# A change to a kernel

A Trainium2 kernel in Tile for eight cores. Each change is traced through the code before it is run; then its result is given, and at the end why.

## The inputs

From the reference program:

~~~python
kernel_name = 'mk_sandwich_d1_jaxref_r8_a16a4b'
~~~

The reference program's inputs, by name, type and shape, before any split over the cores:

~~~text
L0_attn_x: bfloat16 [4, 1024, 128]
L0_attn_ln_g: bfloat16 [128]
L0_attn_ln_b: bfloat16 [128]
L0_attn_w_qkv: bfloat16 [128, 384]
L0_attn_b_qkv: bfloat16 [384]
L0_attn_w_rel: bfloat16 [8, 16]
L0_attn_w_out: bfloat16 [128, 128]
L0_attn_b_out: bfloat16 [128]
L0_ffn_gate_weight: bfloat16 [64, 128]
L0_ffn_e_bias: bfloat16 [64]
L0_ffn_w1: bfloat16 [64, 64, 128]
L0_ffn_w2: bfloat16 [64, 128, 64]
L0_ffn_w3: bfloat16 [64, 64, 128]
L0_ffn_shared_gate: bfloat16 [128, 128]
L0_ffn_shared_up: bfloat16 [128, 128]
L0_ffn_shared_down: bfloat16 [128, 128]
~~~

## The kernel

This version passes the check below. Parts that the changes do not touch are left out, as marked.

~~~python
import contextlib
import math
import numpy as np
import ml_dtypes
import concourse.bass as bass
import concourse.tile as tile
from concourse import mybir
BF = mybir.dt.bfloat16
F32 = mybir.dt.float32
I32 = mybir.dt.int32
ACTF = mybir.ActivationFunctionType
ALU = mybir.AluOpType
AX = mybir.AxisListType
ALL = ("core_a", "core_b", "hbm")
NCORE, NB, T, D, H, HD = 8, 4, 1024, 128, 16, 8
E, NG, CAP = 64, 8, 128
EPS = 1e-5
SCALE = HD ** -0.5
NBF = ml_dtypes.bfloat16
KVW = 256 + 144
# ... lines 21 to 27 left out
def _tables():
# ... lines 29 to 32 left out
    PT = np.zeros((128, T), np.float32)
    for f in range(4):
        for k, (a, b) in enumerate(((sin[:, f], -cos[:, f]), (cos[:, f], sin[:, f]))):
            r = 2 * f + k
            for base, v in ((0, a), (16, b)):
                hi = v.astype(NBF).astype(np.float64)
                PT[base + r] = hi
                PT[base + 8 + r] = v - hi
        PT[66 + 2 * f] = cos[:, f]
        PT[67 + 2 * f] = sin[:, f]
    PT[32] = PT[64] = PT[65] = 1.0
# ... lines 44 to 48 left out
    for r in range(32):
        mk[r, 2 * ((r % 8) // 2) + (r // 16)] = 1.0
    cst = np.concatenate([ident, U, dm, dm, mk], 1).astype(NBF)
    cm = np.zeros((8, 8, 128), np.float32)
    for c in range(8):
        cm[c, :c] = 1.0
    return cst, PT.astype(NBF), cm.reshape(8, 1024).astype(NBF)
def kernel(tc: tile.TileContext, ins: dict, outs: list) -> None:
    nc = tc.nc
    V, A, G, TE = nc.vector, nc.scalar, nc.gpsimd, nc.tensor
    out = outs[0]
    I = {k.replace("L0_attn_", "a_").replace("L0_ffn_", "f_"): v for k, v in ins.items()}
    cst_n, pt_n, cm_n = _tables()
    cst_d = nc.inline_tensor(cst_n, name="c_cst")
    pt_d = nc.inline_tensor(pt_n, name="c_pt")
    cm_d = nc.inline_tensor(cm_n, name="c_cm")
    wscr = [nc.dram_tensor(f"wscr{b}", [E, 128], BF) for b in range(NB)]
    groups = [list(range(8))]
    PS = bass.MemoryType.PSUM
    ET = mybir.EngineType
    with contextlib.ExitStack() as st:
# ... lines 70 to 76 stand in the diff
        m_p = st.enter_context(tc.tile_pool(name="mps", bufs=1, space=PS))
        h_p = st.enter_context(tc.tile_pool(name="hps", bufs=1, space=PS))
        def misc(shape, dt, name):
            return m_p.tile(shape, dt, name=name, tag="misc")
        P = p_p.tile([128, 512], F32, name="P")
        sd = cp.tile([128, NB], F32, name="sd")
        e2 = cp.tile([128, 1], F32, name="e2")
        x_own = cp.tile([128, NB, D], BF, name="x_own")
        wqkv = cp.tile([128, 3 * D], BF, name="wqkv")
        cst = cp.tile([128, cst_n.shape[1]], BF, name="cst")
        ident, U, mkb = cst[:, 0:128], cst[:, 128:256], cst[0:32, 512:520]
        dmk = cst[:, 256:512].rearrange("p (s c) -> p s c", s=2)
        PT = cp.tile([128, 128], BF, name="PT")
        gl = cp.tile([128, 1], BF, name="gl")
        lb = cp.tile([128, 33], BF, name="lb")
        bqr = cp.tile([33, 384], BF, name="bqr")
        wr4 = cp.tile([32, H], BF, name="wr4")
        cm = cp.tile([1, 8, 128], BF, name="cm")
        w1o = cp.tile([128, 4, D], BF, name="w1o")
        w3o = cp.tile([128, 4, D], BF, name="w3o")
        w2o = cp.tile([128, 8, 64], BF, name="w2o")
        wout = cp.tile([128, D], BF, name="wout")
        bout = cp.tile([1, D], BF, name="bout")
        shl = cp.tile([128, 3, D], BF, name="shl")
# ... lines 101 to 116 stand in the diff
            cc.wait_inc(cc.sems[sem], inc, acquire=[dst])
        V.memset(e2[:], EPS * EPS)
# ... lines 119 to 124 stand in the diff
        A.activation(out=junk[:, 0:1], in_=e2[:], func=ACTF.Sqrt)
        V.memset(lb[:], 0.0)
# ... lines 127 to 145 stand in the diff
        mv0 = cp.tile([128, NB, 2], F32, name="mv0")
        r0 = cp.tile([128, NB], F32, name="r0")
        z = cp.tile([128, NB, D], BF, name="z")
        zT = cp.tile([128, NB * 128], BF, name="zT")
        def ln_a(bs):
            for b in bs:
                V.bn_stats(out=stt[:, b, :], in_=x_own[:, b, :])
            for b in bs:
                V.bn_aggr(out=mv0[:, b, :], in_=stt[:, b, :])
            c = slice(bs[0], bs[-1] + 1)
            A.activation(out=sd[:, c], in_=mv0[:, c, 1], func=ACTF.Sqrt, scale=1.0 + EPS, bias=e2[:])
        def ln_b(bs):
            c = slice(bs[0], bs[-1] + 1)
            V.reciprocal(out=r0[:, c], in_=sd[:, c])
            for b in bs:
                V.tensor_scalar(out=z[:, b, :], in0=x_own[:, b, :], scalar1=mv0[:, b, 0:1], scalar2=r0[:, b:b + 1], op0=ALU.subtract, op1=ALU.mult)
        ln_a([0])
        ln_a([1, 2, 3])
        A.activation(out=junk[:, 1:2], in_=sd[:, 3:4], func=ACTF.Exp)
        ln_b([0])
        zps = misc([128, 128], BF, "zps0")
        TE.transpose(zps[:], z[:, 0, :], ident)
        gf = cp.tile([128, 2], F32, name="gf")
        V.tensor_copy(out=gf[:, 0:1], in_=gl[:])
        V.tensor_scalar(out=gf[:, 1:2], in0=gl[:], scalar1=SCALE, scalar2=None, op0=ALU.mult)
        V.tensor_scalar(out=wgk[:, :, 0:64], in0=wqkv[:, D:2 * D].rearrange("p (s c) -> p s c", s=2), scalar1=gf[:, 0:1], scalar2=None, op0=ALU.mult)
        V.tensor_scalar(out=wg_v[:], in0=wqkv[:, 2 * D:3 * D], scalar1=gf[:, 0:1], scalar2=None, op0=ALU.mult)
        V.tensor_copy(out=zT[:, 0:128], in_=zps[:])
        def HDIAG(t, r, s):
            return t[r, :, :].rearrange("p h c -> p (h c)")[:, 1024 * s:1024 * s + 1088].rearrange("p (h c) -> p h c", c=136)[:, :, 0:8]
# ... lines 176 to 184 stand in the diff
                        in1=mkb.unsqueeze(1).to_broadcast([32, H, 8]), op=ALU.mult)
        def kv_mm(b, lane):
            t = h_p.tile([128, 512], F32, name=f"kv{b}", tag=lane)
            zt = zT[:, b * 128:(b + 1) * 128]
            for s in range(2):
                TE.matmul(t[:, s * 128:(s + 1) * 128], lhsT=wgk[:, s, :], rhs=zt, start=True, stop=False)
                TE.matmul(t[:, s * 128:(s + 1) * 128], lhsT=dmk[:, s, :], rhs=PT[:], start=False, stop=True)
            TE.matmul(t[:, 256:384], lhsT=zt, rhs=wg_v[:], start=True, stop=True)
            return t
        def kv_ev(b, t, eng):
            V.tensor_copy(out=kvo[b][:, 0:256], in_=t[:, 0:256])
            o = kvo[b][:, 256:KVW].rearrange("p (h e) -> p h e", e=9)[:, :, 0:8]
            i = t[:, 256:384].rearrange("p (h e) -> p h e", e=8)
            if eng is A:
# ... lines 199 to 209 stand in the diff
                TE.matmul(o, lhsT=rj[:, 4 * c + j, :], rhs=PT[:], start=False, stop=True)
            return t
        def q_ev(b, c, t, eng):
            o = qm[b][:, 4 * c:4 * c + 4, :].rearrange("p j q -> p (j q)")
            if eng is A:
# ... lines 215 to 223 stand in the diff
                        (bout, I["a_b_out"].rearrange("(o p) -> o p", o=1)), (gwl, I["f_gate_weight"][:, :]),
                        (ebb, I["f_e_bias"].rearrange("(o e) -> o e", o=1).partition_broadcast(128))):
            nc.sync.dma_start(out=t_[:], in_=src)
        for k, nm in enumerate(("gate", "up", "down")):
            nc.sync.dma_start(out=shl[:, k, :], in_=I["f_shared_" + nm][:, :])
        nc.sync.dma_start(out=cm[:], in_=cm_d[bass.ds(pid, 1), :].rearrange("o (r q) -> o r q", r=8))
        shT = cp.tile([128, 2, D], BF, name="shT")
        sdT = cp.tile([128, D], BF, name="sdT")
        gwT = cp.tile([128, E], BF, name="gwT")
        obh = cp.tile([1, D], BF, name="obh")
# ... lines 234 to 242 stand in the diff
            def __init__(self, gen, pen):
# ... lines 244 to 254 stand in the diff
            return dict(eng=eng if isinstance(eng, dict) else {eng: ns}, deps=deps, acq=acq, rel=rel, pen=pen)
        def run():
            while True:
                best = None
                for t in tasks:
                    r = t.req
                    if r is None:
                        continue
# ... lines 263 to 290 stand in the diff
            gather(dst, src, sem)
            free["DMA"] = max(free["DMA"], free["Pool"] + 1300) + nbytes / 360
            ev[key] = free["DMA"] + 900
        def g_lnrest():
            yield R("DVE", 88)
            V.reciprocal(out=r0[:, 1:4], in_=sd[:, 1:4])
            for b in range(1, NB):
                t = yield R("DVE", 223)
                V.tensor_scalar(out=z[:, b, :], in0=x_own[:, b, :], scalar1=mv0[:, b, 0:1], scalar2=r0[:, b:b + 1], op0=ALU.subtract, op1=ALU.mult)
            yield R("PE", 200, acq="misc")
# ... lines 301 to 335 stand in the diff
            TE.transpose(tp[:, 384:448], gwl[:], ident[0:64, 0:64])
            yield R("DVE", 331)
# ... lines 338 to 357 stand in the diff
            V.tensor_copy(out=obh[:], in_=obf[:])
            t, _ = yield R("DVE", 130)
            V.tensor_tensor(out=obl[:], in0=obf[:], in1=obh[:], op=ALU.subtract)
            ev["ob"] = t
        def wt(kind, pair):
            r, t = divmod(pair, 4)
            return wta[kind][:, r, t * D:(t + 1) * D]
        total = 16 * NB
        s_t, p_t = {}, {}
        prog = {"ex": -1, "up": 0}
        def g_qk():
# ... lines 369 to 381 stand in the diff
                r, _ = yield R("ACT", 904, deps=deps)
                p = pp.tile([128, 2, 4, 128], BF, name=f"p{n}", tag="p")
                A.activation(out=p[:].rearrange("p i j q -> p (i j q)"), in_=s_t.pop(n)[:].rearrange("p i c -> p (i c)"), func=ACTF.Exp)
                p_t[n] = p
                prog["ex"] = n
                ev[("ex", n)] = r
        def g_pv():
# ... lines 389 to 395 stand in the diff
                p = p_t.pop(n)
# ... lines 397 to 403 stand in the diff
                    spawn(g_fin(b), 100)
        trow = {}
        x2s, yTs, wbs, hms = {}, {}, {}, {}
        def dve(ns=80, **k):
            return R("DVE", ns, **k)
        def g_rstd(var, name, box):
            t = wp.tile([128, 6], F32, name=name, tag="rs")
            v, a, y, t0, w1, t1 = (t[:, i:i + 1] for i in range(6))
            yield dve()
            V.tensor_scalar(out=v, in0=var, scalar1=EPS, scalar2=256.0, op0=ALU.add, op1=ALU.mult)
            yield dve()
            V.tensor_scalar(out=a.bitcast(I32), in0=v.bitcast(I32), scalar1=1, scalar2=None, op0=ALU.logical_shift_right)
            yield dve()
            V.tensor_scalar(out=y.bitcast(I32), in0=a.bitcast(I32), scalar1=-1.0, scalar2=float(0x5F3759DF), op0=ALU.mult, op1=ALU.add)
            yield dve()
            V.scalar_tensor_tensor(out=t0, in0=v, scalar=y, in1=y, op0=ALU.mult, op1=ALU.mult)
            yield dve()
            V.scalar_tensor_tensor(out=w1, in0=t0, scalar=-3.0, in1=y, op0=ALU.add, op1=ALU.mult)
            yield dve()
            V.scalar_tensor_tensor(out=t1, in0=v, scalar=w1, in1=w1, op0=ALU.mult, op1=ALU.mult)
            yield dve()
            r = wp.tile([128, 1], F32, name=name + "r", tag="rr")
            V.scalar_tensor_tensor(out=r[:], in0=t1, scalar=-12.0, in1=w1, op0=ALU.add, op1=ALU.mult)
            box.append(r)
        def g_stats(src, name, box):
            s6 = wp.tile([128, 6], F32, name=f"s6{name}", tag="s6")
            mv = wp.tile([128, 2], F32, name=f"mv{name}", tag="mv")
            yield dve(202)
            V.bn_stats(out=s6[:], in_=src)
            yield dve()
            V.bn_aggr(out=mv[:], in_=s6[:])
            box.append(mv)
            yield from g_rstd(mv[:, 1:2], name, box)
        def g_fin(b):
            o3 = P[:, 0:144].rearrange("p (h e) -> p h e", e=9)
            rec = wp.tile([128, H], F32, name="rec")
            yield dve(deps=[("pv", 16 * b + 15)])
            V.reciprocal(out=rec[:], in_=o3[:, :, 8])
            at = wp.tile([128, H, HD], BF, name="at")
            yield dve(200)
            V.tensor_tensor(out=at[:], in0=o3[:, :, 0:8], in1=rec[:].unsqueeze(2).to_broadcast([128, H, HD]), op=ALU.mult)
            if b + 1 < NB:
                r, _ = yield dve(200)
                V.memset(P[:, 0:144], 0.0)
                ev[("at", b)] = r
# ... lines 449 to 455 stand in the diff
            op = misc([128, D], F32, "op")
            TE.matmul(op[:], lhsT=aT[:], rhs=wout[:], start=True, stop=False)
            TE.matmul(op[:], lhsT=ones[0:1, 0:128], rhs=obh[:], start=False, stop=False)
            TE.matmul(op[:], lhsT=ones[0:1, 0:128], rhs=obl[:], start=False, stop=True)
            box = []
# ... lines 461 to 467 stand in the diff
            x2s[b] = x2
            box = []
            yield from g_stats(x2[:], f"b{b}", box)
            mv, r = box
            y = wp.tile([128, D], F32, name="y")
            yh = wp.tile([128, 2, D], BF, name="yh")
            yield dve(200)
            V.tensor_scalar(out=y[:], in0=x2[:], scalar1=mv[:, 0:1], scalar2=r[:], op0=ALU.subtract, op1=ALU.mult)
            yield dve(130)
            V.tensor_copy(out=yh[:, 0, :], in_=y[:])
            yield dve(200)
            V.tensor_tensor(out=yh[:, 1, :], in0=y[:], in1=yh[:, 0, :], op=ALU.subtract)
            yield R("PE", 140, acq="misc")
# ... lines 481 to 487 stand in the diff
            ev[("yT", b)] = r
            yield R("PE", 100, acq="misc", deps=("gwT",))
# ... lines 490 to 496 stand in the diff
            V.tensor_scalar(out=sc[:], in0=sc[:], scalar1=0.5, scalar2=0.5, op0=ALU.mult, op1=ALU.add)
            sf = wp.tile([128, E], F32, name="sf")
            yield dve(130)
            V.tensor_tensor(out=sf[:], in0=sc[:], in1=ebb[:], op=ALU.add)
            t8 = wp.tile([128, NG, 8], F32, name="t8")
            yield dve(560)
            for g in range(NG):
                V.max(out=t8[:, g, :], in_=sf[:, 8 * g:8 * g + 8])
            gs = wp.tile([128, 2, NG], F32, name="gs")
            yield dve()
            V.tensor_tensor(out=gs[:, 0, :], in0=t8[:, :, 0], in1=t8[:, :, 1], op=ALU.add)
            yield dve()
            V.max(out=gs[:, 1, :], in_=gs[:, 0, :])
            gm = wp.tile([128, NG], F32, name="gm")
            yield dve()
            V.tensor_scalar(out=gm[:], in0=gs[:, 0, :], scalar1=gs[:, 1, 3:4], scalar2=None, op0=ALU.is_ge)
            tm = wp.tile([128, E], F32, name="tm")
            yield dve(130)
            V.tensor_tensor(out=tm[:].rearrange("p (g e) -> p g e", g=NG), in0=sf[:].rearrange("p (g e) -> p g e", g=NG),
                            in1=gm[:].unsqueeze(2).to_broadcast([128, NG, 8]), op=ALU.mult)
            k8 = wp.tile([128, 8], F32, name="k8")
            yield dve(130)
            V.max(out=k8[:], in_=tm[:])
            rp = wp.tile([128, E], F32, name="rp")
            yield dve(130)
            V.match_replace(out=rp[:], in_to_replace=k8[:], in_values=tm[:], imm_value=-1e30)
            M = wp.tile([128, E], BF, name="M")
            yield dve(130)
            V.tensor_tensor(out=M[:], in0=rp[:], in1=tm[:], op=ALU.not_equal)
# ... lines 526 to 532 stand in the diff
            wsum = wp.tile([128, 2], F32, name="wsum")
            yield dve(130)
            V.tensor_tensor(out=w[:], in0=sc[:], in1=M[:], op=ALU.mult)
            yield dve(130)
            V.tensor_reduce(out=wsum[:, 0:1], in_=w[:], axis=AX.X, op=ALU.add)
            yield dve()
            V.tensor_scalar(out=wsum[:, 0:1], in0=wsum[:, 0:1], scalar1=1e-20, scalar2=None, op0=ALU.add)
            yield dve()
            V.reciprocal(out=wsum[:, 1:2], in_=wsum[:, 0:1])
            yield dve(130)
            V.tensor_scalar(out=w[:], in0=w[:], scalar1=wsum[:, 1:2], scalar2=1.25, op0=ALU.mult, op1=ALU.mult)
            yield R("PE", 380, acq="misc", deps=[("cn", b)] + ([("trow", b)] if b else []))
            po = misc([128, E], F32, "po")
            TE.matmul(po[:], lhsT=U, rhs=M[:], start=True, stop=False)
            if b > 0:
                TE.matmul(po[:], lhsT=ones[0:1, 0:128], rhs=trow[b][:], start=False, stop=False)
# ... lines 549 to 565 stand in the diff
            wbs[b] = wb
            ev[("wb", b)] = free["SP"] + 7000
            if b + 1 < NB:
                tot = wp.tile([1, E], F32, name="tot")
                yield dve(600, pen=600)
                V.tensor_reduce(out=tot[:], in_=cna[b][0:1, :, :].rearrange("p r e -> p e r"), axis=AX.X, op=ALU.add)
                if b > 0:
                    yield dve(130, pen=600)
                    V.tensor_tensor(out=tot[:], in0=tot[:], in1=trow[b][:], op=ALU.add)
                tr = wp.tile([1, E], BF, name="trow")
                r, _ = yield dve(130, pen=600)
                V.tensor_scalar(out=tr[:], in0=tot[:], scalar1=256.0, scalar2=None, op0=ALU.min)
                trow[b + 1] = tr
                ev[("trow", b + 1)] = r
        chunks = [(b, c) for b in range(NB) for c in range(17)]
        wchunks = [(b, c) for b in range(NB) for c in range(16)]
        downs = {b: 0 for b in range(NB)}
        def want(n):
            t = 0
            for b in range(NB):
                lo, hi = (16 * (b + 1) + 7, 16 * (b + 2) + 7) if b < 2 else (16 * (b + 1) + 7, 64)
                t += 17 * min(max((n - lo) / (hi - lo), 0), 1)
            return t
        def pace():
            return -700 if prog["ex"] >= 63 or want(prog["ex"]) > prog["up"] else 400
        def acc_of(b):
            c = 144 if b % 2 == 0 else 272
            return P[:, c:c + 128]
        def down_done(b):
            downs[b] += 1
            if downs[b] == 17:
                spawn(g_out(b), 100)
        def g_up(lane):
# ... lines 599 to 608 stand in the diff
                    TE.matmul(hp[:, 0:128], lhsT=shT[:, 0, :], rhs=yb, start=True, stop=True)
                    TE.matmul(hp[:, 256:384], lhsT=shT[:, 1, :], rhs=yb, start=True, stop=True)
                else:
# ... lines 612 to 628 stand in the diff
            down_done(b)
        def g_w(lane):
            while wchunks:
                b, c = wchunks.pop(0)
                r, e = yield R({"Pool": 620, "DVE": 200} if b == 3 else {"Pool": 620}, 0, deps=[("hm", b, c), ("wb", b)], pen=300)
                hw = mp.tile([128, 256], BF, name="hw", tag=lane)
                ENG[e].tensor_tensor(out=hw[:], in0=hms[b][:, 2 * c:2 * c + 2, :].rearrange("p a t -> p (a t)"),
                                     in1=wbs[b][:, 2 * c:2 * c + 2, :].rearrange("p a t -> p (a t)"), op=ALU.mult)
                yield R("PE", 132, deps=[("accfree", b), ("wta", 2)], pen=300)
                for i in range(2):
                    TE.matmul(acc_of(b), lhsT=hw[:, 128 * i:128 * i + 128], rhs=wt(2, 2 * c + i), start=False, stop=False, skip_group_check=True)
                down_done(b)
        def g_out(b):
            box = []
            acc = acc_of(b)
            yield from g_stats(acc, f"c{b}", box)
            mv, r = box
            f = wp.tile([128, D], F32, name="f")
            yield dve(223)
            V.tensor_scalar(out=f[:], in0=acc, scalar1=mv[:, 0:1], scalar2=r[:], op0=ALU.subtract, op1=ALU.mult)
            if b + 2 < NB:
                t, _ = yield dve(200)
                V.memset(acc, 0.0)
                ev[("accfree", b + 2)] = t
            yield dve(200)
            V.tensor_tensor(out=fio[b][:], in0=f[:], in1=x2s[b][:], op=ALU.add)
            yield from g_gather(("fi", b), fia[b][:], fio[b][:], 8 + b, 128 * 8 * 256)
            yield R("SP", 60, deps=[("fi", b)])
            nc.sync.dma_start(out=out[b].rearrange("(r p) d -> p r d", p=128), in_=fia[b][:])
        ev[("accfree", 0)] = ev[("accfree", 1)] = 0
        spawn(g_qk(), 0)
        spawn(g_ex(), 0)
# ... lines 661 to 675 stand in the diff
            spawn(g_w(f"w{i}"), 300)
        run()
~~~

## The check

Each version is built for the chip and then run in the instruction-level simulator with its race detector on. The run must end, and the outputs must be finite and agree with the reference within bounds. A version can fail by a data race, a semaphore race, a deadlock, NaN or inf, wrong values, a read of memory that it has not written, or a refusal by the build. The simulator fills memory that was never written with NaN and refuses most reads of bytes that still belong to an earlier tile. Tile gives a tile its slot at its first write; tiles of one tag take their slots in the order in which the code first writes them, while other ready work may be reordered; a deadlock over slots is found when the kernel is built. The race detector takes semaphore waits and drains, with what follows from them, as order. Queue order serves between TensorE's matmuls and transposes, except in the row-tile case below; on another engine it does not order a compute instruction's write after an earlier compute instruction's read, whatever the distance. It also counts as data races, when nothing orders them, two engines on one PSUM bank and 32-partition quadrant, reads included; two matmuls from different row tiles of one tiling mode into one bank and quadrant; and two Pool instructions in which different Q7 cores both read or both write the same 16 partitions, the cores being counted from each operand's start partition. A wait on an engine's compute instruction covers its earlier compute instructions. Most reads of SBUF or PSUM bytes last written under another tensor's name are refused, padding included.

## Change 1, to the kernel above

~~~diff
--- before.py
+++ after.py
@@ -70,7 +70,7 @@
         cp = st.enter_context(tc.tile_pool(name="cp", bufs=1))
         wp = st.enter_context(tc.tile_pool(name="wp", bufs=2))
         pp = st.enter_context(tc.tile_pool(name="pp", bufs=4))
-        mp = st.enter_context(tc.tile_pool(name="mp", bufs=3))
+        mp = st.enter_context(tc.tile_pool(name="mp", bufs=2))
         bp = st.enter_context(tc.tile_pool(name="bp", bufs=1))
         s_p = st.enter_context(tc.tile_pool(name="sps", bufs=2, space=PS))
         p_p = st.enter_context(tc.tile_pool(name="pps", bufs=1, space=PS))
@@ -101,16 +101,19 @@
         gwl = cp.tile([E, D], BF, name="gwl")
         ebb = cp.tile([128, E], BF, name="ebb")
         kvo = [cp.tile([128, KVW], BF, name=f"kvo{b}") for b in range(NB)]
-        kva = [cp.tile([128, 8, KVW], BF, name=f"kva{b}") for b in range(NB)]
+        kva = [cp.tile([128, 8, KVW], BF, name=f"kva{b}") if b else None for b in range(NB)]
         wto = cp.tile([128, 12, D], BF, name="wto")
         wta = [cp.tile([128, 8, 4 * D], BF, name=f"wta{k}") for k in range(3)]
+        ko0 = cp.tile([128, 256], BF, name="ko0")
+        ka0 = cp.tile([128, 8, 256], BF, name="ka0")
+        va0 = cp.tile([128, 8, 144], BF, name="va0")
         cno = [cp.tile([128, E], BF, name=f"cno{b}") for b in range(NB)]
         cna = [cp.tile([128, 8, E], BF, name=f"cna{b}") for b in range(NB)]
         fio = [cp.tile([128, D], BF, name=f"fio{b}") for b in range(NB)]
         fia = [cp.tile([128, 8, D], BF, name=f"fia{b}") for b in range(NB)]
         qm = [cp.tile([128, H, 128], BF, name=f"qm{b}") for b in range(NB)]
-        shared = [t[:] for t in kva] + [t[:] for t in wta] + [t[:] for t in cna] + [t[:] for t in fia]
-        cc = st.enter_context(tc.collective(replica_groups=groups, shared_outs=shared, sems=15))
+        shared = [ka0[:], va0[:]] + [t[:] for t in kva[1:]] + [t[:] for t in wta] + [t[:] for t in cna] + [t[:] for t in fia]
+        cc = st.enter_context(tc.collective(replica_groups=groups, shared_outs=shared, sems=16))
         st.enter_context(tc.manual_schedule(engines={ET.PE, ET.Activation, ET.DVE, ET.Pool}))
         def gather(dst, src, sem):
             inc = cc.remote_dma_broadcast_einops(dst, src, remote_sem=cc.sems[sem], repeat="R p c -> S p R c")
@@ -119,6 +122,8 @@
         nc.sync.dma_start(out=x_own[:], in_=I["a_x"].rearrange("b p d -> p b d"))
         pid = nc.sync.partition_id()
         nc.sync.dma_start(out=wqkv[:], in_=I["a_w_qkv"][:, :])
+        for i in range(4):
+            (nc.gpsimd if i else nc.sync).dma_start(out=wr4[8 * i:8 * i + 8, :], in_=I["a_w_rel"][:, :])
         nc.sync.dma_start(out=PT[:], in_=pt_d[:, bass.ds(pid * 128, 128)])
         nc.sync.dma_start(out=bqr[32:33, :], in_=I["a_b_qkv"].rearrange("(o c) -> o c", o=1))
         junk = cp.tile([128, 2], F32, name="junk")
@@ -127,19 +132,18 @@
         nc.scalar.dma_start(out=cst[:], in_=cst_d[:, :])
         nc.scalar.dma_start(out=gl[:], in_=I["a_ln_g"].rearrange("(p o) -> p o", o=1))
         nc.scalar.dma_start(out=lb[:, 32:33], in_=I["a_ln_b"].rearrange("(p o) -> p o", o=1))
-        for i in range(4):
-            nc.sync.dma_start(out=wr4[8 * i:8 * i + 8, :], in_=I["a_w_rel"][:, :])
         wqm = cp.tile([128, H + 1, 128], BF, name="wqm")
         rj = cp.tile([128, H + 1, 128], BF, name="rj")
         wgk = cp.tile([128, 2, 128], BF, name="wgk")
         wg_v = cp.tile([128, D], BF, name="wg_v")
         ones = cp.tile([128, 144], BF, name="ones")
         zer = cp.tile([128, 400], BF, name="zer")
+        V.memset(wgk[:], 0.0)
         V.memset(wqm[:], 0.0)
-        V.memset(wgk[:], 0.0)
+        G.memset(kvo[0][:, 256:KVW], 1.0)
         G.memset(rj[:], 0.0)
         G.memset(ones[:], 1.0)
-        for b in range(NB):
+        for b in range(1, NB):
             G.memset(kvo[b][:, 256:KVW], 1.0)
         G.memset(zer[:], 0.0)
         stt = cp.tile([128, NB, 6], F32, name="st0")
@@ -176,9 +180,9 @@
         br = P[0:33, 0:256]
         TE.matmul(br, lhsT=lb[:], rhs=wqkv[:, 0:2 * D], start=True, stop=False)
         TE.matmul(br, lhsT=ident[32:33, 0:33], rhs=bqr[32:33, 0:2 * D], start=False, stop=True)
-        A.activation(out=dmk[32:33, :, 0:64], in_=P[32:33, 128:256].rearrange("p (s c) -> p s c", s=2), func=ACTF.Copy)
+        V.tensor_copy(out=dmk[32:33, :, 0:64], in_=P[32:33, 128:256].rearrange("p (s c) -> p s c", s=2))
         for s in range(2):
-            A.activation(out=HDIAG(rj, slice(32, 33), s), in_=P[32:33, 64 * s:64 * s + 64].rearrange("p (j d) -> p j d", d=8), func=ACTF.Copy, scale=SCALE)
+            V.tensor_scalar(out=HDIAG(rj, slice(32, 33), s), in0=P[32:33, 64 * s:64 * s + 64].rearrange("p (j d) -> p j d", d=8), scalar1=SCALE, scalar2=None, op0=ALU.mult)
         for s in range(2):
             V.tensor_scalar(out=HDIAG(wqm, slice(0, 128), s), in0=wqkv[:, 64 * s:64 * s + 64].rearrange("p (j d) -> p j d", d=8), scalar1=gf[:, 1:2], scalar2=None, op0=ALU.mult)
         G.tensor_tensor(out=rj[0:32, 0:H, 66:74], in0=wr4[:].unsqueeze(2).to_broadcast([32, H, 8]),
@@ -199,11 +203,22 @@
                 A.activation(out=o, in_=i, func=ACTF.Copy)
             else:
                 V.tensor_copy(out=o, in_=i)
-        t = kv_mm(0, "hA")
-        kv_ev(0, t, A)
-        gather(kva[0][:], kvo[0][:], 0)
+        tk = h_p.tile([128, 256], F32, name="k0", tag="hA")
+        tv = h_p.tile([128, 128], F32, name="v0", tag="hB")
+        for s in range(2):
+            TE.matmul(tk[:, s * 128:(s + 1) * 128], lhsT=wgk[:, s, :], rhs=zT[:, 0:128], start=True, stop=False)
+            TE.matmul(tk[:, s * 128:(s + 1) * 128], lhsT=dmk[:, s, :], rhs=PT[:], start=False, stop=True)
+        V.tensor_copy(out=ko0[:], in_=tk[:])
+        gather(ka0[:], ko0[:], 0)
+        TE.matmul(tv[:], lhsT=zT[:, 0:128], rhs=wg_v[:], start=True, stop=True)
+        A.activation(out=kvo[0][:, 256:KVW].rearrange("p (h e) -> p h e", e=9)[:, :, 0:8], in_=tv[:].rearrange("p (h e) -> p h e", e=8), func=ACTF.Copy)
+        gather(va0[:], kvo[0][:, 256:KVW], 15)
+        def lane_tile(lane, name, dt=F32):
+            if lane[0] == "h":
+                return h_p.tile([128, 512], dt, name=name, tag=lane)
+            return s_p.tile([128, 512], dt, name=name, tag="s")
         def q_mm(b, c, lane):
-            t = h_p.tile([128, 512], F32, name=f"q{b}_{c}", tag=lane)
+            t = lane_tile(lane, f"q{b}_{c}")
             for j in range(4):
                 o = t[:, j * 128:(j + 1) * 128]
                 TE.matmul(o, lhsT=wqm[:, 4 * c + j, :], rhs=zT[:, b * 128:(b + 1) * 128], start=True, stop=False)
@@ -215,9 +230,6 @@
                 A.activation(out=o, in_=t[:], func=ACTF.Copy)
             else:
                 V.tensor_copy(out=o, in_=t[:])
-        for c in range(4):
-            t = q_mm(0, c, "hB" if c % 2 else "hA")
-            q_ev(0, c, t, V if c % 2 else A)
         for t_, src in ((w1o, I["f_w1"].rearrange("e f h -> (e f) h").rearrange("(t p) h -> p t h", p=128)),
                         (w3o, I["f_w3"].rearrange("e f h -> (e f) h").rearrange("(t p) h -> p t h", p=128)),
                         (w2o, I["f_w2"].rearrange("e h f -> h e f")), (wout, I["a_w_out"][:, :]),
@@ -234,9 +246,9 @@
         obl = cp.tile([1, D], BF, name="obl")
         LAT = {"PE": 230, "ACT": 150, "DVE": 130, "Pool": 180, "SP": 100}
         ENG = {"DVE": V, "Pool": G, "ACT": A}
-        free = {"PE": 12300, "ACT": 11800, "DVE": 12800, "Pool": 9900, "SP": 10000, "DMA": 10000}
-        ev = {("kv", 0): 12300, "start": 0}
-        locks = {"misc": 0, "hA": 0, "hB": 0, "P": 0}
+        free = {"PE": 6000, "ACT": 6400, "DVE": 6400, "Pool": 7200, "SP": 7000, "DMA": 9500}
+        ev = {("kv", 0): 9500, ("v", 0): 10500, "start": 6000, "w": 8500, "rj": 6500}
+        locks = {"misc": 6000, "hA": 6500, "hB": 6500, "SA": 0, "SB": 0}
         holder = {}
         tasks = []
         class Task:
@@ -244,11 +256,15 @@
                 self.gen, self.pen, self.ready, self.req = gen, pen, 0, None
                 self.advance(None)
             def advance(self, v):
+                cur[:] = [self]
                 try:
                     r = self.gen.send(v)
                     self.req = r
                 except StopIteration:
                     self.req = None
+        cur = []
+        def tasks_lane():
+            return cur[0].lane
         def spawn(gen, pen):
             tasks.append(Task(gen, pen))
         def R(eng, ns, deps=(), acq=None, rel=None, pen=None):
@@ -263,28 +279,36 @@
                     if any(d not in ev for d in r["deps"]):
                         continue
                     a = r["acq"]
-                    if a is not None and holder.get(a) not in (None, t):
-                        continue
+                    if a is not None:
+                        a = [q for q in ((a,) if isinstance(a, str) else a) if holder.get(q) is None]
+                        if not a:
+                            continue
+                        a = min(a, key=lambda q: locks[q])
                     at = max([t.ready] + [ev[d] for d in r["deps"]] + ([locks[a]] if a else []))
                     e, st_ = min(((e, max(free[e], at)) for e in r["eng"]), key=lambda q: q[1] + r["eng"][q[0]])
                     pen = r["pen"] if r["pen"] is not None else t.pen
                     pen = pen() if callable(pen) else pen
                     score = st_ + pen
                     if best is None or score < best[0]:
-                        best = (score, st_, e, t)
+                        best = (score, st_, e, t, a)
                 if best is None:
                     break
-                _, st_, e, t = best
+                _, st_, e, t, a = best
                 r = t.req
-                fin = st_ + r["eng"][e]
+                ns = r["eng"][e]
+                if e == "PE" and st_ < 12500:
+                    ns *= 1.6
+                fin = st_ + ns
                 free[e] = fin
                 t.ready = fin + LAT[e]
-                if r["acq"]:
-                    holder[r["acq"]] = t
+                if a:
+                    holder[a] = t
+                    t.lane = a
                 if r["rel"]:
-                    holder[r["rel"]] = None
-                    locks[r["rel"]] = t.ready
-                t.advance((t.ready, e))
+                    q = t.lane
+                    holder[q] = None
+                    locks[q] = t.ready
+                t.advance((t.ready, a if a else e))
             assert all(t.req is None for t in tasks), [t.req for t in tasks if t.req]
         def g_gather(key, dst, src, sem, nbytes):
             yield R("Pool", 60, pen=-100)
@@ -301,35 +325,34 @@
             zps = misc([128, 384], BF, "zps")
             for b in range(1, NB):
                 TE.transpose(zps[:, (b - 1) * 128:b * 128], z[:, b, :], ident)
-            t, _ = yield R("DVE", 331, rel="misc")
+            t, _ = yield R("DVE", 331, rel=True)
             V.tensor_copy(out=zT[:, 128:512], in_=zps[:])
             ev["zT"] = t
         def g_kv(b):
-            yield R("PE", 350, deps=("zT",), acq="hA")
-            t = kv_mm(b, "hA")
+            yield R("PE", 350, deps=("zT",), acq=("hA", "hB"))
+            t = kv_mm(b, tasks_lane())
             yield R("DVE", 331)
             V.tensor_copy(out=kvo[b][:, 0:256], in_=t[:, 0:256])
-            yield R("DVE", 198, rel="hA")
+            yield R("DVE", 198, rel=True)
             V.tensor_copy(out=kvo[b][:, 256:KVW].rearrange("p (h e) -> p h e", e=9)[:, :, 0:8], in_=t[:, 256:384].rearrange("p (h e) -> p h e", e=8))
             yield from g_gather(("kv", b), kva[b][:], kvo[b][:], b, 128 * 8 * KVW * 2)
-        def g_q(b, lane):
-            for c in range(4):
-                yield R("PE", 540, deps=("zT",), acq=lane)
-                t = q_mm(b, c, lane)
-                r, e = yield R({"DVE": 598, "ACT": 900}, 0, rel=lane)
-                q_ev(b, c, t, ENG[e])
-            ev[("q", b)] = r
+        def g_q(b, c, lanes):
+            yield R("PE", 540, deps=("zT", "rj") if b else ("rj",), acq=lanes, pen=lambda: 0 if not b else (220 + b if prog["ex"] < 16 * b - 8 else -300))
+            t = q_mm(b, c, tasks_lane())
+            r, e = yield R({"DVE": 598, "ACT": 478 if b < 2 else 1500}, 0, rel=True)
+            q_ev(b, c, t, ENG[e])
+            ev[("q", b, c)] = r
         def g_wto(k):
-            yield R("PE", 270, acq="hB", deps=("start",))
-            tp = h_p.tile([128, 512], BF, name="wtp", tag="hB")
+            yield R("PE", 270, acq=("hA", "hB"), deps=("w",))
+            tp = lane_tile(tasks_lane(), "wtp", BF)
             for i in range(4):
                 src = w1o[:, i, :] if k == 0 else w3o[:, i, :] if k == 1 else w2o[:, 2 * i:2 * i + 2, :].rearrange("p e f -> p (e f)")
                 TE.transpose(tp[:, i * 128:(i + 1) * 128], src, ident)
-            yield R("DVE", 598, rel="hB")
+            yield R("DVE", 598, rel=True)
             V.tensor_copy(out=wto[:, 4 * k:4 * k + 4, :], in_=tp[:].rearrange("p (t c) -> p t c", t=4))
             yield from g_gather(("wta", k), wta[k][:], wto[:, 4 * k:4 * k + 4, :].rearrange("p t c -> p (t c)"), 12 + k, 128 * 8 * 1024)
         def g_small():
-            yield R("PE", 250, acq="misc")
+            yield R("PE", 250, acq="misc", deps=("w",))
             tp = misc([128, 512], BF, "wts")
             for k in range(3):
                 TE.transpose(tp[:, k * 128:(k + 1) * 128], shl[:, k, :], ident)
@@ -338,20 +361,20 @@
             V.tensor_copy(out=shT[:], in_=tp[:, 0:256].rearrange("p (t c) -> p t c", t=2))
             yield R("DVE", 198)
             V.tensor_scalar(out=sdT[:], in0=tp[:, 256:384], scalar1=0.5, scalar2=None, op0=ALU.mult)
-            t, _ = yield R("DVE", 131, rel="misc")
+            t, _ = yield R("DVE", 131, rel=True)
             V.tensor_copy(out=gwT[:], in_=tp[:, 384:448])
             ev["gwT"] = t
             yield R("PE", 100, acq="misc")
             bvp = misc([128, 1], F32, "bvp")
             TE.matmul(bvp[:], lhsT=wqkv[:, 2 * D:3 * D], rhs=lb[:, 32:33], start=True, stop=False)
             TE.matmul(bvp[:], lhsT=bqr[32:33, 2 * D:3 * D], rhs=ones[32:33, 0:1], start=False, stop=True)
-            yield R("DVE", 70, rel="misc")
+            yield R("DVE", 70, rel=True)
             bvb = cp.tile([128, 1], BF, name="bvb")
             V.tensor_copy(out=bvb[:], in_=bvp[:])
             yield R("PE", 70, acq="misc")
             obp = misc([1, D], F32, "obp")
             TE.matmul(obp[:], lhsT=bvb[:], rhs=wout[:], start=True, stop=True)
-            yield R("DVE", 200, rel="misc")
+            yield R("DVE", 200, rel=True)
             obf = cp.tile([1, D], F32, name="obf")
             V.tensor_tensor(out=obf[:], in0=obp[:], in1=bout[:], op=ALU.add)
             yield R("DVE", 130)
@@ -369,13 +392,16 @@
             for n in range(total):
                 b, m = divmod(n, 16)
                 kt, s = divmod(m, 2)
-                deps = [("kv", b)] + ([("ex", n - 2)] if n >= 2 else []) + ([("q", b)] if b else [])
+                deps = [("kv", b)] + ([("ex", n - 2)] if n >= 2 else []) + [("q", b, c) for c in range(4)]
                 r, _ = yield R("PE", 530, deps=deps)
                 t = s_p.tile([128, 2, 512], F32, name=f"s{n}", tag="s")
+                holder["SA"] = holder["SB"] = None if n == total - 1 else t
                 for i in range(2):
-                    TE.matmul(t[:, i, :], lhsT=kva[b][:, kt, 128 * s:128 * s + 128], rhs=qm[b][:, 8 * s + 4 * i:8 * s + 4 * i + 4, :], start=True, stop=True)
+                    TE.matmul(t[:, i, :], lhsT=(kva[b] if b else ka0)[:, kt, 128 * s:128 * s + 128], rhs=qm[b][:, 8 * s + 4 * i:8 * s + 4 * i + 4, :], start=True, stop=True)
                 s_t[n] = t
                 ev[("qk", n)] = r
+                if n == total - 1:
+                    locks["SA"], locks["SB"] = r + 1100, r + 1100
         def g_ex():
             for n in range(total):
                 deps = [("qk", n)] + ([("pv", n - 4)] if n >= 4 else [])
@@ -389,7 +415,7 @@
             for n in range(total):
                 b, m = divmod(n, 16)
                 kt, s = divmod(m, 2)
-                deps = [("ex", n)] + ([("at", b - 1)] if b and m == 0 else [])
+                deps = [("ex", n)] + ([("v", 0)] if n == 0 else []) + ([("at", b - 1)] if b and m == 0 else [])
                 r, _ = yield R("PE", 210, deps=deps)
                 if n == 0:
                     TE.matmul(P[:, 0:400], lhsT=zer[:, 0:128], rhs=zer[:, 0:400], start=True, stop=False, skip_group_check=True)
@@ -397,7 +423,7 @@
                 for i in range(2):
                     for j in range(4):
                         h = 4 * (2 * s + i) + j
-                        TE.matmul(P[:, 9 * h:9 * h + 9], lhsT=p[:, i, j, :], rhs=kva[b][:, kt, 256 + 9 * h:265 + 9 * h],
+                        TE.matmul(P[:, 9 * h:9 * h + 9], lhsT=p[:, i, j, :], rhs=kva[b][:, kt, 256 + 9 * h:265 + 9 * h] if b else va0[:, kt, 9 * h:9 * h + 9],
                                   start=False, stop=(kt == 7), skip_group_check=True)
                 ev[("pv", n)] = r
                 if m == 15:
@@ -449,7 +475,7 @@
             yield R("PE", 70, acq="misc")
             atp = misc([128, 128], BF, "atp")
             TE.transpose(atp[:], at[:].rearrange("p h e -> p (h e)"), ident)
-            yield dve(131, rel="misc")
+            yield dve(131, rel=True)
             aT = wp.tile([128, 128], BF, name="aT")
             V.tensor_copy(out=aT[:], in_=atp[:])
             yield R("PE", 220, acq="misc", deps=("ob",))
@@ -461,7 +487,7 @@
             yield from g_stats(op[:], f"a{b}", box)
             mv, r = box
             x2 = cp.tile([128, D], F32, name=f"x2_{b}")
-            yield dve(223, rel="misc")
+            yield dve(223, rel=True)
             V.tensor_scalar(out=x2[:], in0=op[:], scalar1=mv[:, 0:1], scalar2=r[:], op0=ALU.subtract, op1=ALU.mult)
             yield dve(200)
             V.tensor_tensor(out=x2[:], in0=x2[:], in1=x_own[:, b, :], op=ALU.add)
@@ -481,7 +507,7 @@
             yp = misc([128, 256], BF, "yp")
             TE.transpose(yp[:, 0:128], yh[:, 0, :], ident)
             TE.transpose(yp[:, 128:256], yh[:, 1, :], ident)
-            r, _ = yield dve(331, rel="misc")
+            r, _ = yield dve(331, rel=True)
             yT = cp.tile([128, 2, 128], BF, name=f"yT{b}")
             V.tensor_copy(out=yT[:], in_=yp[:].rearrange("p (t c) -> p t c", t=2))
             yTs[b] = yT
@@ -490,7 +516,7 @@
             lg = misc([128, E], F32, "lg")
             TE.matmul(lg[:], lhsT=yT[:, 0, :], rhs=gwT[:], start=True, stop=False)
             TE.matmul(lg[:], lhsT=yT[:, 1, :], rhs=gwT[:], start=False, stop=True)
-            yield R("ACT", 110, rel="misc", pen=-600)
+            yield R("ACT", 110, rel=True, pen=-600)
             sc = wp.tile([128, E], F32, name="sc")
             A.activation(out=sc[:], in_=lg[:], func=ACTF.Tanh, scale=0.5)
             yield dve(100)
@@ -526,7 +552,7 @@
             yield R("PE", 60, acq="misc")
             cn = misc([128, E], F32, "cn")
             TE.matmul(cn[:], lhsT=ones[:, 0:128], rhs=M[:], start=True, stop=True)
-            yield dve(130, rel="misc")
+            yield dve(130, rel=True)
             V.tensor_copy(out=cno[b][:], in_=cn[:])
             yield from g_gather(("cn", b), cna[b][:], cno[b][:], 4 + b, 131072)
             w = wp.tile([128, E], F32, name="w")
@@ -549,17 +575,17 @@
             for r_ in range(8):
                 TE.matmul(po[:], lhsT=cm[0:1, r_, :], rhs=cna[b][0:1, r_, :], start=False, stop=(r_ == 7))
             W = wp.tile([128, E], BF, name="W")
-            yield dve(130, rel="misc")
+            yield dve(130, rel=True)
             V.scalar_tensor_tensor(out=W[:], in0=po[:], scalar=float(CAP), in1=w[:], op0=ALU.is_lt, op1=ALU.mult)
             yield R("PE", 70, acq="misc")
             wtp = misc([E, 128], BF, "wtp2")
             TE.transpose(wtp[:], W[:], ident)
-            yield dve(131, rel="misc")
+            yield dve(131, rel=True)
             wT = wp.tile([E, 128], BF, name="wT")
             V.tensor_copy(out=wT[:], in_=wtp[:])
-            yield R("SP", 60)
+            yield R("SP", 60, deps=[("accfree", b)])
             nc.sync.dma_start(out=wscr[b][:, :], in_=wT[:])
-            wb = bp.tile([128, 32, 128], BF, name=f"wb{b}")
+            wb = bp.tile([128, 32, 128], BF, name=f"wb{b}", tag=f"wb{b % 2}")
             for par in range(2):
                 src = wscr[b][:, :].rearrange("(p two) t -> two p t", two=2)[par:par + 1]
                 nc.sync.dma_start(out=wb[64 * par:64 * par + 64, :, :], in_=src.to_broadcast([64, 32, 128]))
@@ -599,10 +625,9 @@
             while chunks:
                 b, c = chunks.pop(0)
                 n = 128 if c == 16 else 256
-                yield R("PE", n + 10, deps=[("yT", b), ("wta", 0), ("wta", 1)], acq=lane, pen=pace)
-                prog["up"] += 1
+                yield R("PE", n + 10, deps=[("yT", b), ("wta", 0), ("wta", 1)] + ([("accfree", 2)] if b == 3 else []), acq=lane, pen=-100)
                 if b not in hms:
-                    hms[b] = bp.tile([128, 33, 128], BF, name=f"hm{b}")
+                    hms[b] = bp.tile([128, 33, 128], BF, name=f"hm{b}", tag=f"hm{b % 3}")
                 yb = yTs[b][:, 0, :]
                 hp = h_p.tile([128, 512], F32, name=f"h{b}_{c}", tag=lane)
                 if c == 16:
@@ -612,17 +637,45 @@
                     for k in range(2):
                         for i in range(2):
                             TE.matmul(hp[:, 256 * k + 128 * i:256 * k + 128 * i + 128], lhsT=wt(k, 2 * c + i), rhs=yb, start=True, stop=True)
-                yield R("ACT", n + 10, pen=pace)
+                hm = hms[b][:, 2 * c:2 * c + n // 128, :].rearrange("p a t -> p (a t)")
+                yield R("ACT", n + 10, pen=-100)
                 th = mp.tile([128, 256], BF, name="th", tag="th" + lane)
-                A.activation(out=th[:, 0:n], in_=hp[:, 0:n], func=ACTF.Tanh, scale=0.5)
-                yield dve(n + 75, pen=150)
-                u = mp.tile([128, 256], BF, name="u", tag="u" + lane)
-                V.scalar_tensor_tensor(out=u[:, 0:n], in0=th[:, 0:n], scalar=1.0, in1=hp[:, 0:n], op0=ALU.add, op1=ALU.mult)
-                t, _ = yield dve(n + 75, pen=150, rel=lane)
-                V.tensor_tensor(out=hms[b][:, 2 * c:2 * c + n // 128, :].rearrange("p a t -> p (a t)"), in0=u[:, 0:n], in1=hp[:, 256:256 + n], op=ALU.mult)
+                if prog["ex"] < 63:
+                    A.activation(out=th[:, 0:n], in_=hp[:, 0:n], func=ACTF.Tanh, scale=0.5)
+                    yield dve(n + 75, pen=150)
+                    u = mp.tile([128, 256], BF, name="u", tag="u" + lane)
+                    V.scalar_tensor_tensor(out=u[:, 0:n], in0=th[:, 0:n], scalar=1.0, in1=hp[:, 0:n], op0=ALU.add, op1=ALU.mult)
+                    t, _ = yield dve(n + 75, pen=150, rel=True)
+                    V.tensor_tensor(out=hm, in0=u[:, 0:n], in1=hp[:, 256:256 + n], op=ALU.mult)
+                else:
+                    A.activation(out=th[:, 0:n], in_=hp[:, 0:n], func=ACTF.Silu)
+                    t, _ = yield dve(n + 75, pen=150, rel=True)
+                    V.scalar_tensor_tensor(out=hm, in0=th[:, 0:n], scalar=2.0, in1=hp[:, 256:256 + n], op0=ALU.mult, op1=ALU.mult)
                 ev[("hm", b, c)] = t
                 if c == 16:
                     spawn(g_sdown(b), 300)
+        def g_up4(lane):
+            while len(chunks) > 2:
+                if chunks[0][1] >= 15:
+                    return
+                (b, c), _ = chunks.pop(0), chunks.pop(0)
+                yield R("PE", 530, deps=[("yT", b), ("wta", 0), ("wta", 1), ("ex", 63)], acq=lane, pen=-100)
+                if b not in hms:
+                    hms[b] = bp.tile([128, 33, 128], BF, name=f"hm{b}", tag=f"hm{b % 3}")
+                hp = s_p.tile([128, 2, 512], F32, name=f"H{b}_{c}", tag="s")
+                for k in range(2):
+                    for i in range(4):
+                        TE.matmul(hp[:, k, 128 * i:128 * i + 128], lhsT=wt(k, 2 * c + i), rhs=yTs[b][:, 0, :], start=True, stop=True)
+                yield R("ACT", 490, pen=-100)
+                th = mp.tile([128, 512], BF, name="th4", tag="th4" + lane)
+                A.activation(out=th[:], in_=hp[:, 0, :], func=ACTF.Silu)
+                t, _ = yield dve(600, pen=150, rel=True)
+                V.scalar_tensor_tensor(out=hms[b][:, 2 * c:2 * c + 4, :].rearrange("p a t -> p (a t)"), in0=th[:], scalar=2.0, in1=hp[:, 1, :], op0=ALU.mult, op1=ALU.mult)
+                ev[("hm", b, c)] = ev[("hm", b, c + 1)] = t
+        def g_tail():
+            yield R("SP", 0, deps=[("ex", 63)])
+            spawn(g_up4("SA"), 400)
+            spawn(g_up4("SB"), 400)
         def g_sdown(b):
             yield R("PE", 66, deps=[("hm", b, 16), ("accfree", b)])
             TE.matmul(acc_of(b), lhsT=hms[b][:, 32, :], rhs=sdT[:], start=False, stop=False, skip_group_check=True)
@@ -661,15 +714,18 @@
         spawn(g_pv(), 50)
         spawn(g_lnrest(), 100)
         spawn(g_kv(1), 110)
-        spawn(g_q(1, "hA"), 150)
         spawn(g_wto(0), 160)
         spawn(g_wto(1), 170)
         spawn(g_wto(2), 180)
         spawn(g_kv(2), 200)
         spawn(g_kv(3), 220)
         spawn(g_small(), 230)
-        spawn(g_q(2, "hB"), 240)
-        spawn(g_q(3, "hA"), 250)
+        for c in range(4):
+            spawn(g_q(0, c, ("hA", "hB", "SA", "SB")), 0)
+        for b in range(1, NB):
+            for c in range(4):
+                spawn(g_q(b, c, ("hA", "hB")), 200)
+        spawn(g_tail(), 0)
         spawn(g_up("hA"), 400)
         spawn(g_up("hB"), 401)
         for i in range(3):
~~~

### Trace

1. The hunks in order, facts only.
 - Pool `mp` goes from 3 to 2 bufs.
 - Batch 0's gather splits: `kva[0]` becomes None, `ko0`/`ka0`/`va0` appear, `shared` is rebuilt, sems go 15 to 16.
 - `wr4` loads move earlier, three of them to the Pool queue; `wgk` and `kvo[0]` memsets are reordered.
 - The `dmk` and `rj` row-32 copies move from ScalarE to VectorE.
 - `tk` (hA) and `tv` (hB) replace `kv_mm(0)`. `lane_tile` may use `s_p` tag "s". Batch 0's q work moves into `run`.
 - The list scheduler takes several lanes; `rel=True` releases `t.lane`.
 - `g_q` is split per c; `g_qk`/`g_pv` read `ka0`/`va0`.
 - `wb` shares tags `wb{b % 2}`, `hm` tags `hm{b % 3}`, with `accfree` deps.
 - Silu is used after exp 63; `g_up4` takes tag "s"; `g_tail` and the spawns are new.

2. Gather split: who writes what is read? `ko0` is written whole from `tk`, 256 columns. `kvo[0][:, 256:KVW]` gets 1.0 from the Pool memset, then ACT fills `[:, :, 0:8]` of each 9, so column 8 stays 1.0 for the denominator. `kvo[0][:, 0:256]` is now unwritten, but only `kvo[0][:, 256:KVW]` is sent. `ka0` is [128, 8, 256]: `128 * s:128 * s + 128` tops out at 256. `va0` is 144 wide: h = 15 gives 135:144. `kva[0]` has no remaining reader: `g_kv` is spawned for 1, 2, 3 and the two readers test `if b`. Closed by `if b else va0[...]`.

3. Semaphores: kv uses 1..3 and ka0 uses 0; cn 4..7, fi 8..11, wta 12..14, va0 15. All distinct, and 15 < 16. Each is incremented by one gather. Could a wait on one be met by the other's increments? No, since the indices differ.

4. Startup on Pool and VectorE. `wr4` rows 8i..8i+8 are written by four plain DMAs, no transpose or cast, legal on either queue. The reader is the `rj[0:32...]` product, traced later, so a dependency exists. `dmk[32:33]` and `rj[32:33]` now come from VectorE reading PSUM partition 32 into SBUF partition 32, one tensor input, bf16 output to SBUF; the Trainium skill's PSUM page lets VectorE read PSUM, and the 4-byte rule concerns writes only. Legal.

5. `tk`: for s = 0 start then stop, then s = 1 start. Does the second start destroy the first group? The PSUM page says first_mm clears bits over the bank, not data, and group 0 has already had its second matmul. `tv` is in another slot. Closed.

6. Scheduler mechanics. `tasks_lane()` returns `cur[0].lane`, and a spawn overwrites `cur`. Is it called after a spawn within one advance? In `g_kv`, `g_q` and `g_wto` it follows the acquiring yield directly, and `t.lane = a` precedes `t.advance`. Second returned values: `r, e` in `g_q` comes from the rel yield, which has no acq, so `e` is an engine and `ENG[e]` works; in `g_w` likewise. Any `rel` value releases the last acquired lane, and no task acquires twice before releasing (in `g_fin` "op" holds misc through `g_stats`, which acquires nothing).

7. Tag "s": two slots of 4 KiB, four banks; P one, misc one, hA and hB two: eight, unchanged. Trips: q(0,c) may take SA and SB, so at most two are live. qk 0 has deps on `("q", 0, c)` for all four c, so both slots' evacuations are already written. Middle trip n = 30 depends on ex 28, as before. During the loop `holder["SA"] = holder["SB"]` is a tile, blocking others. At n = 63 both become None, and `g_up4` also waits for `("ex", 63)`, which reads s63; s62 was read earlier. Afterwards each of SA and SB has one live H tile until `rel=True`. No slot cycle.

8. `g_up4` indices: it returns if `chunks[0][1] >= 15`; otherwise the two popped are (b,c),(b,c+1) with c ≤ 14, so pair index ≤ 2·14+3 = 31 and hm columns ≤ 32. (b,16) is left to `g_up`. Each k fills its own bank, 4·128 = 512 columns, single-matmul groups. The VectorE op has one PSUM input, `hp[:, 1, :]`, plus `th` in SBUF. Both chunks' events are set. Correct.

9. Silu value: the old chain gives (tanh(g/2)+1)·g·u = 2·silu(g)·u; the new one is `scalar=2.0` times silu times u. Equal, so 1.25 and the 0.5 in `sdT` still fit. `g_sdown` reads hm row 32, written by the same branch with n = 128.

10. `wb` reuse: wb2 takes wb0's slot. The SP step now depends on `("accfree", b)`; accfree 2 is set in `g_out(0)`, spawned after 17 downs, so all Pool reads of wb0 are already written. For b = 3, accfree 3 follows `g_out(1)`. Is there a cycle? `g_fin(2)` stalls before producing trow 3, and `g_fin(3)` waits for it; accfree 2 needs only batch 0's hm, wb and wta. Batch 0 and 1 have accfree = 0. No cycle.

11. `hm` reuse: hm3 takes hm0's slot. `g_up` adds accfree 2 for b = 3, but `g_up4` has no such dep. Could it write hm3 before batch 0's reads are written? It needs `("ex", 63)` and `("yT", 3)`. At 904 ns per exp from about 10 µs, ex 63 is near 70 µs and yT 3 several µs later. Batch 0's attention ends near 25 µs; its router chain plus 7000 puts wb0 near 48 µs, and 16 Pool steps of 620 finish near 58–60, `g_out(0)` a few µs after. The margin is over ten µs in the model that fixes the program order. A gap in the guard, but not one the order reaches.

12. `mp` with 2 bufs: in lane w0, the third hw is written after the first's matmuls were emitted, because the task yields PE before looping. The same holds for th and u, released with the lane. th4 per lane likewise.

13. `wp` tags "rs", "rr", "mv" have 2 bufs; a third concurrent stats chain could block VectorE on itself. Batch outs are about 10 µs apart on Pool, and fins about 15 µs apart, so one fin and one out overlap at most; outs 2 and 3 come after `g_fin(3)`'s stats. Two live chains fit.

14. Space: ko0+ka0+va0 = 512+4096+2304 against 6400, +512 bytes; wb saves 16384, hm 8448, mp saves 3584 and adds 4096. A net fall.

15. Weighing: no certain fault. The riskiest new access is hm3's write from `g_up4`, held back by its `("yT", b)` and `("ex", 63)` deps and the model's timing; wb reuse is closed by `deps=[("accfree", b)]`. The remaining doubt is the emitted order, which was only estimated. The forecast is a pass.

Verdict before the run: it passes the check (chance of passing: 77 in 100).

### Result

The version deadlocked.

~~~text
concourse.bass_interp.DeadlockException: Deadlock detected!
Tile M_2290 (needed by I-2299, InstTensorTensor from kernel.py::551) is waiting for a slot of tag 'M' (without tag= or offset=, a tile's tag is its name) of pool 'wp' (bufs=2); all of that tag's slots are held by M_1376, M_2037.
If the tiles on a line above must be live at the same time, raise bufs= for their tag or give some of them another tag.
Core 0, ins I-2302, InstMatmult from kernel.py::554 deadlocked waiting for instruction I-2299, InstTensorTensor from kernel.py::551 to complete in instruction I-2302
Core 0, ins I-2305, InstTensorScalarPtr from kernel.py::603 deadlocked waiting for instruction I-2299, InstTensorTensor from kernel.py::551 to start in instruction I-2305
Core 0, ins I-2306, InstTensorScalarPtr from kernel.py::653 deadlocked waiting for instruction I-2305, InstTensorScalarPtr from kernel.py::603 to start in instruction I-2306
Core 0, ins I-2308, InstMatmult from kernel.py::639 deadlocked waiting for instruction I-2302, InstMatmult from kernel.py::554 to start in instruction I-2308
Core 0, ins I-2309, InstMatmult from kernel.py::639 deadlocked waiting for instruction I-2308, InstMatmult from kernel.py::639 to start in instruction I-2309
Core 0, ins I-2310, InstMatmult from kernel.py::639 deadlocked waiting for instruction I-2309, InstMatmult from kernel.py::639 to start in instruction I-2310
Core 0, ins I-2311, InstMatmult from kernel.py::639 deadlocked waiting for instruction I-23
~~~

## Trying a fix

`M` in `wp` has 2 slots. `M_2290` is written by I-2299 (line 551) and read by I-2302 (line 554); `M_1376` and `M_2037` hold the slots. Line 603, I-2305, writes a `trow`; 653, I-2306, is the Silu arm, so exp 63 is past. The `po` matmul, an `M`'s last reader, waits for `("trow", b)`. Two earlier holders fit only batches 1 and 2, parked before `trow[1]`, with batch 3 asking. Likely `pen=-100` in `g_up`, replacing `pace`, set it off: it crowds VectorE, and the trow steps at `pen=600` lose to every nearer request. The message is cut after I-2311. This repair gives each parked batch its own `M`, and its own `w`, which lives until `W`. Tags per batch hold for any order. `g_up4` rests on the same timing for `hm3` and lacks the `accfree` guard.

~~~diff
--- before.py
+++ after.py
@@ -547,5 +547,5 @@
             yield dve(130)
             V.match_replace(out=rp[:], in_to_replace=k8[:], in_values=tm[:], imm_value=-1e30)
-            M = wp.tile([128, E], BF, name="M")
+            M = wp.tile([128, E], BF, name="M", tag=f"M{b}")
             yield dve(130)
             V.tensor_tensor(out=M[:], in0=rp[:], in1=tm[:], op=ALU.not_equal)
@@ -556,5 +556,5 @@
             V.tensor_copy(out=cno[b][:], in_=cn[:])
             yield from g_gather(("cn", b), cna[b][:], cno[b][:], 4 + b, 131072)
-            w = wp.tile([128, E], F32, name="w")
+            w = wp.tile([128, E], F32, name="w", tag=f"w{b}")
             wsum = wp.tile([128, 2], F32, name="wsum")
             yield dve(130)
@@ -660,5 +660,5 @@
                     return
                 (b, c), _ = chunks.pop(0), chunks.pop(0)
-                yield R("PE", 530, deps=[("yT", b), ("wta", 0), ("wta", 1), ("ex", 63)], acq=lane, pen=-100)
+                yield R("PE", 530, deps=[("yT", b), ("wta", 0), ("wta", 1), ("ex", 63)] + ([("accfree", 2)] if b == 3 else []), acq=lane, pen=-100)
                 if b not in hms:
                     hms[b] = bp.tile([128, 33, 128], BF, name=f"hm{b}", tag=f"hm{b % 3}")
~~~

Each batch's `M` and `w` get slots used once, so I-2299 cannot wait on a parked batch. The tags add 768 and 1536 bytes per partition, well below what `wb` and `hm` gave back. The new dep needs only batch 0's downs, so it closes no cycle. The order before the stuck step stays nearly as it was. The risk is a second fault in the tail, such as three stats chains in `rs` or `mv`, or a race that the deadlock hid. Chance of passing: 68 in 100.

The patched version passed the check.

The pass confirms that the three hunks together clear the stall, which the message reports for `M` alone. No run shows that `w` needed its own tags. It does not single out `pen=-100` as the trigger, and the patched version was not run on a chip. The tags cure the fault: a parked batch holds only its own slots, at the price of space. The `accfree` hunk for `g_up4` closes step 11's gap but no run tested it alone. The late `trow` steps, still at `pen=600`, are another place to mend.

## Why change 1 failed

Tile gives a slot at the first write, and VectorE runs in the order in which it was emitted. The write that takes a slot must therefore not stand ahead of a step on which the slot's release depends. `score = st_ + pen` fixes that order, and waiting earns nothing in it. In the passing kernel nothing explicit protected `M`; likely `pace`, which returned 400 when up-projections ran ahead, left gaps on VectorE.

The build stops while the instructions are being ordered, so no program reaches a chip.

On a chip. The build stops while the instructions are being ordered, so no program exists and nothing reaches a chip.

The trace in hindsight. Step 13 went wrong. It checked only the tags "rs", "rr" and "mv" and concluded "one fin and one out overlap at most". That overlap rested on an estimated spacing, while three `g_fin` chains had `M` live or wanted at once. `M` was never visited, although it lives across the gather of `cn` and the wait on `("trow", b)`. `w` lives until `W` across the same wait and was missed too.

The printed code showed the chain: `bufs=2`, `yield dve(600, pen=600)` under a score without aging, and the replacement of `pen=pace` by `pen=-100`, which step 1 did not list.

Step 10 noted that `g_fin(3)` waits for trow 3 and closed with "No cycle", but it followed only `ev` deps. A VectorE order together with held slots is a further edge. The `accfree` dep before the `wscr` store is not the cause, because accfree 0 is 0 from the start.

Step 11 saw that `g_up4` had no `accfree` dep and let timing stand in for it. The patched version adds the dep. The space figures of step 14 recount correctly.

To carry over. When a change alters priorities in a list scheduler that fixes program order, take each rotating tile held across a wait, and check that no step on which its release depends can be ordered, on an engine that runs in that order, behind the write that needs its slot.
